# A change to a kernel

A Trainium2 kernel in Tile for eight cores. Each change is traced through the code before it is run; then its result is given, and at the end why.

## The inputs

From the reference program:

~~~python
kernel_name = 'mk_conv_preact_d2_conv_nchw16_c7ac28'
_drawn_inputs = setup_float32
def setup_float32(seed: int = 0):
    np.random.seed(seed)
    _w = jnp.asarray
    def _rec_inputs():
        import jax
        import jax.numpy as jnp
        _gk = jax.random.key(0)
        x = -0.000125 + 0.9999 * jax.random.normal(jax.random.fold_in(_gk, 1), (8, 16, 512, 512), jnp.float32)
        return x
    x = _rec_inputs()
    def _L0_conv_setup():
        import jax, jax.numpy as jnp
        import numpy as np
        from jax import lax
        K = 3
        P = 1
        _CONV_PAD = K - 1 - P
        def _rconv(a, w):
            return lax.conv_general_dilated(a, w, window_strides=(1, 1), padding=[(_CONV_PAD, _CONV_PAD), (_CONV_PAD, _CONV_PAD)], dimension_numbers=('NCHW', 'OIHW', 'NCHW'))
        key = jax.random.key(0)
        k1, k2, k3, k4, k5 = jax.random.split(key, 5)
        N, C_IN, C_OUT, H, W = (8, 16, 16, 512, 512)
        x = jax.random.normal(k1, (N, C_IN, H, W), dtype=jnp.float32)
        scale = 1.0 / np.sqrt(C_IN * K * K)
        w_real = jax.random.normal(k2, (C_IN, C_OUT, K, K), dtype=jnp.float32) * scale
        w_imag = jax.random.normal(k3, (C_IN, C_OUT, K, K), dtype=jnp.float32) * scale
        b_real = jax.random.normal(k4, (C_OUT,), dtype=jnp.float32) * scale
        b_imag = jax.random.normal(k5, (C_OUT,), dtype=jnp.float32) * scale
        return {'x': x, 'w_real': w_real, 'w_imag': w_imag, 'b_real': b_real, 'b_imag': b_imag}
    _L0_conv_all = _L0_conv_setup()
    _L0_conv_in = {k: v for k, v in _L0_conv_all.items() if k in ('w_real', 'w_imag', 'b_real', 'b_imag', )}
    del _L0_conv_all
    def _L1_conv_setup():
        import jax, jax.numpy as jnp
        import numpy as np
        from jax import lax
        KERNEL_SIZE = 15
        def _mean_filter(x, k):
            B, C, H, W = x.shape
            pad = k // 2
            kh = jnp.ones((1, 1, k, 1), x.dtype) / k
            kw = jnp.ones((1, 1, 1, k), x.dtype) / k
            xr = x.reshape(B * C, 1, H, W)
            y = lax.conv_general_dilated(xr, kh, (1, 1), [(pad, pad), (0, 0)])
            y = lax.conv_general_dilated(y, kw, (1, 1), [(0, 0), (pad, pad)])
            return y.reshape(B, C, H, W)
        key = jax.random.key(0)
        x = jax.random.normal(key, (8, 16, 512, 512), dtype=jnp.float32)
        return {'x': x}
    _L1_conv_all = _L1_conv_setup()
    _L1_conv_in = {k: v for k, v in _L1_conv_all.items() if k in ()}
    del _L1_conv_all
    return {
        "x": x,
        "L0_conv_w_real": _L0_conv_in["w_real"],
        "L0_conv_w_imag": _L0_conv_in["w_imag"],
        "L0_conv_b_real": _L0_conv_in["b_real"],
        "L0_conv_b_imag": _L0_conv_in["b_imag"],
    }
def setup_float32(seed=0):
    import zlib
    import numpy as np
    out = dict(_drawn_inputs(seed))
    spreads = {}
    factors = {'L0_conv_b_real': 200.0, 'L0_conv_b_imag': 200.0}
    for name, (base, spread) in spreads.items():
        noise = np.random.default_rng([zlib.crc32(name.encode()), seed]).standard_normal(out[name].shape)
        drawn = base * np.exp(spread * noise) if base else spread * noise
        out[name] = jnp.asarray(drawn.astype(out[name].dtype))
    for name, factor in factors.items():
        out[name] = (out[name] * factor).astype(out[name].dtype)
    return out
def setup_inputs():
    return {k: jnp.asarray(v).astype(jnp.bfloat16) for k, v in setup_float32(0).items()}
~~~

## The kernel

This version passes the check below.

~~~python
import ml_dtypes
import numpy as np
from concourse import bass, mybir
from concourse.libnrt import PhysicalAddress, get_dma_mask_from_physical, logical_to_physical_core_id
bf = mybir.dt.bfloat16
f32 = mybir.dt.float32
u16 = mybir.dt.uint16
ADD, SUB, MUL, POW = (mybir.AluOpType.add, mybir.AluOpType.subtract, mybir.AluOpType.mult, mybir.AluOpType.pow)
ACTF = mybir.ActivationFunctionType
IN_FLIGHT = 3
GROUPS = [list(range(8))]
H = 512
TH = 2 * np.pi / H
BOXR = 7
def tables():
    w = np.arange(256)
    kt = w.reshape(2, 128)
    Cf = np.zeros((128, 4, 2, 129))
    ve = 2 * np.arange(129)
    vo = 2 * np.arange(128) + 1
    for k in range(2):
        ang = TH * np.outer(kt[k], ve)
        Cf[:, k, 0, :] = np.cos(ang)
        Cf[:, k, 1, :] = -np.sin(ang)
        ang = TH * np.outer(kt[k], vo)
        Cf[:, 2 + k, 0, :128] = np.cos(ang)
        Cf[:, 2 + k, 1, :128] = -np.sin(ang)
    Cf[:, :, 1, 0][:, :2] = 0.0
    Cf[:, :2, 1, 128] = 0.0
    Ci = np.zeros((128, 2, 2, 256))
    a = np.arange(128)
    ang = TH * np.outer(2 * a, w)
    cw = np.where(a == 0, 1.0, 2.0)[:, None] / H
    Ci[:, 0, 0] = cw * np.cos(ang)
    Ci[:, 0, 1] = -2.0 / H * np.sin(ang)
    Ci[0, 0, 1] = ((-1.0) ** w) / H
    ang = TH * np.outer(2 * a + 1, w)
    Ci[:, 1, 0] = 2.0 / H * np.cos(ang)
    Ci[:, 1, 1] = -2.0 / H * np.sin(ang)
    ww = np.arange(H)
    Bf = (np.abs(ww[:, None] - ww[None, :]) <= BOXR).astype(float).reshape(4, 128, H)
    Bw = np.zeros((128, 4, 142))
    for k in range(4):
        lo, hi = max(0, 128 * k - 7), min(H, 128 * k + 135)
        Bw[:, k, :hi - lo] = Bf[k][:, lo:hi]
    Bh = np.zeros((128, 3, 128))
    for hin in range(121):
        for ho in range(114):
            Bh[hin, 0, ho] = abs(hin - ho) <= BOXR
    for hin in range(128):
        for ho in range(114):
            Bh[hin, 1, ho] = abs(hin - 7 - ho) <= BOXR
    for c in range(2):
        for hin in range(64):
            for ho in range(64):
                Bh[64 * c + hin, 2, 64 * c + ho] = abs(hin - ho) <= BOXR
    cs = np.zeros((8, 128, 2, 16))
    corr = np.zeros((8, 2, 2, 2, 16, 16, 2, 2, 16))
    Ms = np.zeros((8, 16, 8, 8, 3, 16))
    eye = np.eye(16)
    for r in range(8):
        for half in range(2):
            for g in range(16):
                for h2 in range(2):
                    th = TH * (64 * r + 32 * half + 2 * g + h2)
                    c, s = np.cos(th), np.sin(th)
                    for ri in range(2):
                        p0 = half * 64 + ri * 32 + h2 * 16
                        cs[r, p0:p0 + 16, 0, g] = c
                        cs[r, p0:p0 + 16, 1, g] = -s
                    for ro in range(2):
                        corr[r, half, 0, ro, :, g, ro, h2, :] = eye
                    corr[r, half, 1, 0, :, g, 0, h2, :] = c * eye
                    corr[r, half, 1, 1, :, g, 0, h2, :] = s * eye
                    corr[r, half, 1, 1, :, g, 1, h2, :] = c * eye
                    corr[r, half, 1, 0, :, g, 1, h2, :] = -s * eye
        for h8 in range(8):
            for t in range(8):
                th = TH * (64 * r + 8 * h8 + t)
                Ms[r, :, h8, t, 0, :] = eye
                Ms[r, :, h8, t, 1, :] = np.cos(th) * eye
                Ms[r, :, h8, t, 2, :] = np.sin(th) * eye
    p = np.arange(128)
    i = p % 16
    ri = (p // 32) % 2
    h2 = (p // 16) % 2
    mD = np.zeros((128, 2, 2))
    mO = np.zeros((128, 2, 2))
    mD[p, ri, h2] = 1.0
    mO[p, 1 - ri, h2] = np.where(ri == 0, 1.0, -1.0)
    I2 = np.zeros((128, 2, 2, 16))
    I2[p, ri, h2, i] = 1.0
    ind = (p[:, None] // 16 == i[None, :] // 2).astype(float)
    sel = np.zeros((8, 128, 128))
    for r in range(8):
        sel[r, 2 * r, :] = 1.0
    flag = np.zeros((8, 128, 1)); flag[0] = 1.0
    colm = np.zeros((128, 2))
    colm[:, 0] = 512.0 * (ri == 0)
    colm[:16, 1] = 512.0 * 512.0
    wcol = np.arange(H)
    cnt = np.minimum(wcol + BOXR, H - 1) - np.maximum(wcol - BOXR, 0) + 1
    edge = np.broadcast_to(15.0 - np.concatenate([cnt[:7], cnt[-7:]]), (128, 14))
    nCi = -Cf[:, :, 1, :]
    return dict(Cf=Cf.reshape(128, -1), Ci=Ci.reshape(128, -1), Bw=Bw.reshape(128, -1), Bh=Bh.reshape(128, -1),
                cs=cs.reshape(8, 128, 32), corr=corr.reshape(8, 128, 1024), Ms=Ms.reshape(8, 128, 384),
                mD=mD.reshape(128, 4), mO=mO.reshape(128, 4), I2=I2.reshape(128, 64), ind=ind, sel=sel, flag=flag,
                colm=colm, edge=edge, nCi=nCi.reshape(128, -1), eye=np.eye(128))
def input_shard_spec():
    return {"x": (None, None, ("core_a", "core_b", "hbm"), None)}
def kernel(tc, ins, outs):
    nc = tc.nc
    x, out = ins["x"], outs[0]
    wr_d, wi_d, br_d, bi_d = (ins["L0_conv_" + k] for k in ("w_real", "w_imag", "b_real", "b_imag"))
    NIMG = 8
    T = tables()
    def const_bf(key):
        return nc.inline_tensor(T[key].astype(ml_dtypes.bfloat16), name="tab_" + key)
    def const_f(key):
        return nc.inline_tensor(np.ascontiguousarray(T[key].astype(np.float32)), name="tab_" + key)
    pid = nc.sync.partition_id()
    recv = nc.dram_tensor("recv_out", [NIMG, 16, H, H], bf)
    from contextlib import ExitStack
    with ExitStack() as st:
        cp = st.enter_context(tc.sbuf_pool(name="consts", bufs=1))
        xp = st.enter_context(tc.sbuf_pool(name="xp", bufs=2))
        zp = st.enter_context(tc.sbuf_pool(name="zp", bufs=3))
        yp = st.enter_context(tc.sbuf_pool(name="yp", bufs=2))
        sp = st.enter_context(tc.sbuf_pool(name="sp", bufs=3))
        pbig = st.enter_context(tc.psum_pool(name="pbig", bufs=3))
        psml = st.enter_context(tc.psum_pool(name="psml", bufs=2))
        xns = {}
        def load_x(n):
            t_ = xp.tile([128, 8, H], bf, name="xn", bufs=3)
            nc.scalar.dma_start(out=t_[:].rearrange("p t w -> p (t w)"),
                                in_=x[n].rearrange("i h w -> (i h w)").rearrange("(p f) -> p f", p=128))
            xns[n] = t_
        load_x(0)
        def ld(key, shape, dt=bf, dyn=False):
            t_ = cp.tile(shape, dt, name="c_" + key)
            src = const_bf(key) if dt == bf else const_f(key)
            if dyn:
                nc.sync.dma_start(out=t_[:], in_=src[bass.ds(pid, 1)].rearrange("o p f -> (o p) f"))
            else:
                nc.sync.dma_start(out=t_[:], in_=src[:, :])
            return t_
        Ms = ld("Ms", [128, 384], dyn=True)
        eye = ld("eye", [128, 128])
        Cf = ld("Cf", [128, 4 * 2 * 129])
        wsr = cp.tile([128, 16, 9], bf, name="wsr")
        wsi = cp.tile([128, 16, 9], bf, name="wsi")
        for k in range(8):
            nc.sync.dma_start(out=wsr[16 * k:16 * k + 16], in_=wr_d.rearrange("i o a b -> i o (a b)"))
            nc.gpsimd.dma_start(out=wsi[16 * k:16 * k + 16], in_=wi_d.rearrange("i o a b -> i o (a b)"))
        cs = ld("cs", [128, 32], f32, dyn=True)
        mD = ld("mD", [128, 4], f32)
        mO = ld("mO", [128, 4], f32)
        ind = ld("ind", [128, 128], f32)
        colm = ld("colm", [128, 2], f32)
        I2 = ld("I2", [128, 64])
        nCi = ld("nCi", [128, 4 * 129])
        corr = ld("corr", [128, 1024], dyn=True)
        Ci = ld("Ci", [128, 1024])
        flag = ld("flag", [128, 1], f32, dyn=True)
        sel = ld("sel", [128, 128], f32, dyn=True)
        Bw = ld("Bw", [128, 4 * 142])
        Bh = ld("Bh", [128, 384])
        edge = ld("edge", [128, 14], f32)
        Cf4 = Cf[:].rearrange("p (k r v) -> p k r v", k=4, r=2)
        nCi3 = nCi[:].rearrange("p (k v) -> p k v", k=4)
        Ci4 = Ci[:].rearrange("p (a r w) -> p a r w", a=2, r=2)
        corr3 = corr[:].rearrange("p (g n) -> p g n", g=16)
        Bw3 = Bw[:].rearrange("p (k w) -> p k w", k=4)
        Bh3 = Bh[:].rearrange("p (v w) -> p v w", v=3)
        Ms3 = Ms[:].rearrange("p (t j) -> p t j", t=8)
        ones1 = cp.tile([128, 1], f32, name="ones1")
        nc.vector.memset(ones1[:], 1.0)
        ones128 = cp.tile([128, 128], f32, name="ones128")
        nc.vector.memset(ones128[:], 1.0)
        onerow = cp.tile([64, 128], bf, name="onerow")
        nc.vector.memset(onerow[:], 0.0)
        nc.vector.memset(onerow[0:1, :], 1.0)
        brow = cp.tile([64, 64], bf, name="brow")
        nc.vector.memset(brow[:], 0.0)
        nc.gpsimd.dma_start(out=brow[0:1, 0:16], in_=br_d[None, :])
        nc.gpsimd.dma_start(out=brow[0:1, 32:48], in_=bi_d[None, :])
        nc.vector.tensor_scalar(brow[:], brow[:], flag[0:64, 0:1], None, MUL)
        K = cp.tile([128, 16, 3, 64], bf, name="K")
        Wg = cp.tile([128, 3, 128], bf, name="Wg")
        def make_weights():
            comp = cp.tile([128, 6, 3, 16], f32, name="comp")
            for tap in range(3):
                def w_(s, ky):
                    return s[:, :, 3 * ky + 2 - tap]
                nc.vector.tensor_copy(comp[:, 0, tap, :], w_(wsr, 1))
                nc.vector.tensor_copy(comp[:, 1, tap, :], w_(wsi, 1))
                nc.vector.tensor_tensor(comp[:, 2, tap, :], w_(wsr, 0), w_(wsr, 2), ADD)
                nc.vector.tensor_tensor(comp[:, 3, tap, :], w_(wsi, 0), w_(wsi, 2), ADD)
                nc.vector.tensor_tensor(comp[:, 4, tap, :], w_(wsi, 2), w_(wsi, 0), SUB)
                nc.vector.tensor_tensor(comp[:, 5, tap, :], w_(wsr, 0), w_(wsr, 2), SUB)
            base = cp.tile([128, 3, 3, 4, 16], f32, name="wbase")
            tmpw = cp.tile([128, 12, 3, 16], f32, name="tmpw")
            for b in range(3):
                for n4 in range(4):
                    tw = tmpw[:, 4 * b + n4]
                    nc.vector.tensor_scalar(tw, comp[:, 2 * b + 1], mO[:, n4:n4 + 1], None, MUL)
                    nc.vector.scalar_tensor_tensor(base[:, b, :, n4, :], comp[:, 2 * b], mD[:, n4:n4 + 1], tw, MUL, ADD)
            basef = base[:].rearrange("p b t n o -> p b (t n o)")
            Kf = K[:].rearrange("p g t n -> p g (t n)")
            for g in range(16):
                tk = sp.tile([128, 192], f32, name="tk")
                nc.vector.scalar_tensor_tensor(tk[:], basef[:, 1], cs[:, g:g + 1], basef[:, 0], MUL, ADD)
                nc.vector.scalar_tensor_tensor(Kf[:, g], basef[:, 2], cs[:, 16 + g:17 + g], tk[:], MUL, ADD)
            nc.gpsimd.memset(Wg[:], 0.0)
            for c in range(4):
                j, ky = (1, 0) if c < 2 else (0, 2)
                rows = slice(32 * c, 32 * c + 16)
                for tap in range(3):
                    for ro in range(2):
                        if c % 2 == ro:
                            src, sg = wsr, -1.0 / 512
                        else:
                            src, sg = wsi, (1.0 if ro == 0 else -1.0) / 512
                        o0 = 32 * j + 16 * ro
                        nc.gpsimd.tensor_scalar(Wg[rows, tap, o0:o0 + 16], src[rows, :, 3 * ky + 2 - tap], sg, None, MUL)
            nc.gpsimd.tensor_copy(Wg[:, :, 64:128], Wg[:, :, 0:64])
        S = {}
        def evac(eng, out_, in_):
            if eng == "act":
                nc.scalar.copy(out_, in_)
            else:
                nc.vector.tensor_copy(out_, in_)
        def stage_a(n):
            xn = xns.pop(n)
            if n + 1 < NIMG:
                load_x(n + 1)
            pay = sp.tile([128, 196], u16, name="pay")
            payf = pay[:].bitcast(f32)
            junk = sp.tile([128, 8 * H], bf, name="junk", bufs=1)
            nc.scalar.activation(junk[:], xn[:].rearrange("p t w -> p (t w)"), ACTF.Square, accum_out=payf[:, 96:97])
            nc.vector.memset(payf[:, 97:98], 0.0)
            sd = xp.tile([128, 8, H], bf, name="sd", bufs=1)
            nc.vector.tensor_tensor(sd[:, :, 0:256], xn[:, :, 0:256], xn[:, :, 256:512], ADD)
            nc.vector.tensor_tensor(sd[:, :, 256:512], xn[:, :, 0:256], xn[:, :, 256:512], SUB)
            ps = psml.tile([128, 512], f32, name="sm")
            for k in range(4):
                for t in range(8):
                    nc.tensor.matmul(ps[:, 48 * k:48 * k + 48], lhsT=sd[:, t, 128 * k:128 * k + 128], rhs=Ms3[:, t, :],
                                     start=(t == 0), stop=(t == 7))
            nc.vector.tensor_copy(pay[:].bitcast(bf)[:, 0:192], ps[:, 0:192])
            r1 = sp.tile([128, 8, 196], u16, name="r1", bufs=2)
            with tc.collective(replica_groups=GROUPS, shared_outs=[r1[:]], sems=1, stream="st") as cc:
                inc = cc.remote_dma_broadcast_einops(r1[:], pay[:], remote_sem=cc.sems[0], repeat="R p f -> S p R f")
                cc.wait_inc(cc.sems[0], inc, acquire=[r1[:]])
            xT = xp.tile([128, 4, 1024], bf, name="xT", bufs=1)
            for tp in range(4):
                pt = psml.tile([128, 4, 256], bf, name="sm")
                for th in range(2):
                    for k in range(4):
                        nc.tensor.transpose(pt[:, k, 128 * th:128 * th + 128], sd[:, 2 * tp + th, 128 * k:128 * k + 128], eye[:])
                for th in range(2):
                    t = 2 * tp + th
                    nc.vector.tensor_copy(xT[:].rearrange("p k (h t i) -> p k h t i", h=8, t=8)[:, :, :, t, :],
                                          pt[:, :, 128 * th:128 * th + 128].rearrange("p k (i h) -> p k h i", i=16))
            Z = zp.tile([128, 16, 258], bf, name="Z", bufs=3)
            nc.gpsimd.memset(Z[:, :, 0:1], 0.0)
            for gp in range(8):
                pz = pbig.tile([128, 2, 512], f32, name="big")
                for gg in range(2):
                    g = 2 * gp + gg
                    for par in range(2):
                        c0, nn = (128, 129) if par == 0 else (0, 128)
                        for kk in range(2):
                            k = 2 * par + kk
                            for c in range(4):
                                half, ri = c // 2, c % 2
                                q0 = 32 * (half * 16 + g)
                                nc.tensor.matmul(pz[32 * c:32 * c + 32, gg, c0:c0 + nn], lhsT=xT[:, k, q0:q0 + 32],
                                                 rhs=Cf4[:, k, ri, 0:nn], start=(kk == 0), stop=(kk == 1),
                                                 tile_position=(0, 32 * c))
                evac("act", Z[:, 2 * gp:2 * gp + 2, 1:258], pz[:, :, 0:257])
            S[n] = dict(r1=r1, Z=Z)
        def stage_b(n):
            r1, Z = S[n]["r1"], S[n]["Z"]
            ss = sp.tile([128, 193], f32, name="ss", bufs=2)
            nc.vector.tensor_reduce(ss[:, 0:192], r1[:].bitcast(bf)[:, :, 0:192].rearrange("p r f -> p f r"), axis=mybir.AxisListType.X, op=ADD)
            nc.vector.tensor_reduce(ss[:, 192:193], r1[:].bitcast(f32)[:, :, 96:97].rearrange("p r f -> p f r"),
                                    axis=mybir.AxisListType.X, op=ADD)
            Sb = sp.tile([128, 4, 48], bf, name="Sb", bufs=2)
            nc.vector.tensor_copy(Sb[:], ss[:, 0:192])
            gsr = sp.tile([128, 8, 8, 2], f32, name="gsr", bufs=2)
            t16 = sp.tile([128, 8, 2], f32, name="t16", bufs=2)
            t8 = sp.tile([128, 8, 1], f32, name="t8", bufs=2)
            nc.vector.tensor_tensor(t16[:].rearrange("p a b -> p (a b)"), ss[:, 0:16], ss[:, 48:64], ADD)
            nc.vector.tensor_tensor(t8[:], t16[:, :, 0:1], t16[:, :, 1:2], ADD)
            nc.vector.tensor_copy(gsr[:], t8[:].unsqueeze(1).to_broadcast([128, 8, 8, 2]))
            pst = psml.tile([128, 512], f32, name="sm")
            nc.tensor.matmul(pst[:, 0:1], lhsT=gsr[:].rearrange("p a b c -> p (a b c)"), rhs=ones1[:], start=True, stop=True)
            nc.tensor.matmul(pst[:, 1:2], lhsT=ind[:], rhs=ss[:, 192:193], start=True, stop=True)
            v = sp.tile([128, 8], f32, name="v", bufs=3)
            nc.vector.tensor_scalar(v[:, 0:2], pst[:, 0:2], 1.0 / (2 * H * H), None, MUL)
            nc.vector.tensor_scalar(v[:, 2:3], v[:, 0:1], -1.0, None, MUL)
            nc.vector.scalar_tensor_tensor(v[:, 3:4], v[:, 0:1], v[:, 2:3], v[:, 1:2], MUL, ADD)
            nc.vector.tensor_scalar(v[:, 3:4], v[:, 3:4], 1e-5, None, ADD)
            nc.scalar.sqrt(v[:, 4:5], v[:, 3:4])
            nc.vector.reciprocal(v[:, 4:5], v[:, 4:5])
            rstd = v[:, 4:5]
            nc.vector.tensor_scalar(v[:, 5:7], colm[:], v[:, 0:1], None, MUL)
            nc.tensor.matmul(pst[:, 2:3], lhsT=sel[:], rhs=v[:, 0:1], start=True, stop=True)
            mg = sp.tile([128, 1], f32, name="mg", bufs=3)
            nc.vector.tensor_copy(mg[:], pst[:, 2:3])
            W = yp.tile([128, 16, 3, 64], bf, name="W", bufs=1)
            nc.vector.tensor_scalar(W[:].rearrange("p g t n -> p (g t n)"), K[:].rearrange("p g t n -> p (g t n)"), rstd, None, MUL)
            nc.vector.tensor_tensor(W[:, :, 1, :], W[:, :, 1, :], I2[:].unsqueeze(1).to_broadcast([128, 16, 64]), ADD)
            nc.vector.tensor_scalar(Z[:, :, 129:130], Z[:, :, 129:130], v[:, 5:6], None, SUB)
            pv = psml.tile([128, 512], f32, name="sm")
            nc.vector.memset(pv[:, 0:257], 0.0)
            for par in range(2):
                c0, nn = (128, 129) if par == 0 else (0, 128)
                for kk in range(2):
                    k = 2 * par + kk
                    a, z = (kk == 0), (kk == 1)
                    kw = dict(skip_group_check=True)
                    nc.tensor.matmul(pv[0:32, c0:c0 + nn], lhsT=Sb[:, k, 0:32], rhs=Cf4[:, k, 0, 0:nn], start=a, stop=z, tile_position=(0, 0), **kw)
                    nc.tensor.matmul(pv[32:64, c0:c0 + nn], lhsT=Sb[:, k, 0:32], rhs=Cf4[:, k, 1, 0:nn], start=a, stop=z, tile_position=(0, 32), **kw)
                    nc.tensor.matmul(pv[64:96, c0:c0 + nn], lhsT=Sb[:, k, 16:48], rhs=Cf4[:, k, 0, 0:nn], start=a, stop=False, tile_position=(0, 64), **kw)
                    nc.tensor.matmul(pv[96:128, c0:c0 + nn], lhsT=Sb[:, k, 16:48], rhs=Cf4[:, k, 1, 0:nn], start=a, stop=False, tile_position=(0, 96), **kw)
                    nc.tensor.matmul(pv[64:80, c0:c0 + nn], lhsT=Sb[:, k, 32:48], rhs=nCi3[:, k, 0:nn], start=False, stop=z, tile_position=(0, 64), **kw)
                    nc.tensor.matmul(pv[96:112, c0:c0 + nn], lhsT=Sb[:, k, 32:48], rhs=Cf4[:, k, 0, 0:nn], start=False, stop=z, tile_position=(0, 96), **kw)
            Sv = sp.tile([128, 258], bf, name="Sv", bufs=2)
            nc.vector.memset(Sv[:, 0:1], 0.0)
            nc.vector.tensor_scalar(Sv[:, 1:258], pv[:, 0:257], rstd, None, MUL)
            nc.vector.tensor_scalar(Sv[:, 129:130], pv[:, 128:129], v[:, 6:7], rstd, SUB, MUL)
            pg = psml.tile([128, 512], f32, name="sm")
            for vt, offs in ((0, (0, 129, 1)), (1, (129, 1, 130))):
                for tap in range(3):
                    nc.tensor.matmul(pg[:, 128 * vt:128 * vt + 128], lhsT=Wg[:, tap, :], rhs=Sv[:, offs[tap]:offs[tap] + 128],
                                     start=(tap == 0), stop=(tap == 2))
            nc.tensor.matmul(pg[:, 256:257], lhsT=Wg[:, 0, :], rhs=Sv[:, 128:129], start=True, stop=False)
            nc.tensor.matmul(pg[:, 256:257], lhsT=Wg[:, 1, :], rhs=Sv[:, 257:258], start=False, stop=True)
            G = sp.tile([128, 257], bf, name="G", bufs=2)
            nc.vector.tensor_copy(G[:], pg[:, 0:257])
            Y = yp.tile([128, 2, 16, 2, 64], bf, name="Y", bufs=1)
            for g4 in range(4):
                py = pbig.tile([128, 2, 512], f32, name="big")
                for gg in range(4):
                    g = 4 * g4 + gg
                    for vt, offs in ((0, (0, 129, 1)), (1, (129, 1, 130))):
                        o0 = gg * 128 + vt * 64
                        for tap in range(3):
                            for h in range(2):
                                r = slice(64 * h, 64 * h + 64)
                                nc.tensor.matmul(py[:, h, o0:o0 + 64], lhsT=Z[r, g, offs[tap]:offs[tap] + 128], rhs=W[r, g, tap, :],
                                                 start=(tap == 0), stop=False, tile_position=(64 * h, 0))
                        for h in range(2):
                            r = slice(64 * h, 64 * h + 64)
                            last = not (g == 0 and h == 0)
                            nc.tensor.matmul(py[:, h, o0:o0 + 64], lhsT=G[r, 128 * vt:128 * vt + 128], rhs=corr3[r, g, :],
                                             start=False, stop=last, tile_position=(64 * h, 0))
                            if not last:
                                nc.tensor.matmul(py[:, h, o0:o0 + 64], lhsT=onerow[:], rhs=brow[:], start=False, stop=True,
                                                 tile_position=(0, 0))
                evac("act", Y[:, :, 4 * g4:4 * g4 + 4].rearrange("p h g t n -> p h (g t n)"), py[:])
            pl = pbig.tile([128, 2, 512], f32, name="big")
            for g in range(16):
                o0 = 32 * g
                for h in range(2):
                    r = slice(64 * h, 64 * h + 64)
                    tp_ = (64 * h, 0)
                    last = not (g == 0 and h == 0)
                    nc.tensor.matmul(pl[0:1, h, o0:o0 + 32], lhsT=Z[r, g, 128:129], rhs=W[r, g, 0, 0:32], start=True, stop=False, tile_position=tp_)
                    nc.tensor.matmul(pl[0:1, h, o0:o0 + 32], lhsT=Z[r, g, 257:258], rhs=W[r, g, 1, 0:32], start=False, stop=False, tile_position=tp_)
                    nc.tensor.matmul(pl[0:1, h, o0:o0 + 32], lhsT=G[r, 256:257], rhs=corr3[r, g, 0:32], start=False, stop=last, tile_position=tp_)
                    if not last:
                        nc.tensor.matmul(pl[0:1, h, o0:o0 + 32], lhsT=onerow[:, 0:1], rhs=brow[:, 0:32], start=False, stop=True, tile_position=tp_)
            evac("act", Y[0:1, :, :, 0, 32:64], pl[0:1].rearrange("p h (g n) -> p h g n", g=16))
            X1 = yp.tile([128, 8, 4, 2, 64], bf, name="X1", bufs=2)
            for q in range(4):
                h, g0 = q // 2, 8 * (q % 2)
                pp = pbig.tile([128, 2, 512], f32, name="big")
                for wt in range(2):
                    for par in range(2):
                        for ri in range(2):
                            nc.tensor.matmul(pp[:, wt, 256 * par:256 * par + 256], lhsT=Ci4[:, par, ri, 128 * wt:128 * wt + 128],
                                             rhs=Y[:, h, g0:g0 + 8, par, 32 * ri:32 * ri + 32], start=(ri == 0), stop=(ri == 1))
                qs = sp.tile([128, 2, 256], bf, name="qs", bufs=2)
                evac("act", qs[:], pp[:, :, 256:512])
                for wt in range(2):
                    P_ = pp[:, wt, 0:256].rearrange("p (h c o) -> p c o h", h=16, c=8)
                    Q_ = qs[:, wt].rearrange("p (h c o) -> p c o h", h=16, c=8)
                    nc.vector.tensor_tensor(X1[:, :, wt, :, 16 * q:16 * q + 16], P_, Q_, ADD)
                    nc.vector.tensor_tensor(X1[:, :, 2 + wt, :, 16 * q:16 * q + 16], P_, Q_, SUB)
            r2 = yp.tile([128, 8, 512], bf, name="r2", bufs=2)
            with tc.collective(replica_groups=GROUPS, shared_outs=[r2[:]], sems=1, stream="a2a") as cc:
                inc = cc.remote_dma_broadcast_einops(r2[:], X1[:].rearrange("p c t o h -> p c (t o h)"), remote_sem=cc.sems[0],
                                                     rearrange="R p S f -> S p R f")
                cc.wait_inc(cc.sems[0], inc, acquire=[r2[:]])
            S[n] = dict(r2=r2, mg=mg)
        def stage_c(n):
            r2, mg = S[n]["r2"], S[n]["mg"]
            xr = xp.tile([128, 8, H], bf, name="xr", bufs=1)
            acc = sp.tile([128, 2], f32, name="acc", bufs=2)
            nc.vector.tensor_scalar(xr[:].rearrange("p k (r h) -> p k r h", r=8), r2[:].rearrange("p r (k h) -> p k r h", k=8),
                                    1.0, 0.0, MUL, ADD, accum_out=acc[:, 0:1])
            junk = sp.tile([128, 8 * H], bf, name="junk", bufs=1)
            nc.scalar.activation(junk[:], xr[:].rearrange("p k h -> p (k h)"), ACTF.Square, accum_out=acc[:, 1:2])
            pst = psml.tile([128, 512], f32, name="sm")
            nc.tensor.matmul(pst[:, 0:2], lhsT=ones128[:], rhs=acc[:], start=True, stop=True)
            v = sp.tile([128, 8], f32, name="v2", bufs=2)
            nc.vector.tensor_scalar(v[:, 0:2], pst[:, 0:2], 1.0 / (2 * H * H), None, MUL)
            nc.vector.tensor_scalar(v[:, 2:3], v[:, 0:1], -1.0, None, MUL)
            nc.vector.scalar_tensor_tensor(v[:, 3:4], v[:, 0:1], v[:, 2:3], v[:, 1:2], MUL, ADD)
            nc.vector.tensor_scalar(v[:, 3:4], v[:, 3:4], 1e-5, None, ADD)
            nc.scalar.sqrt(v[:, 4:5], v[:, 3:4])
            nc.vector.reciprocal(v[:, 4:5], v[:, 4:5])
            nc.vector.tensor_scalar(v[:, 5:6], v[:, 4:5], 1.0 / 225, None, MUL)
            nc.vector.tensor_scalar(v[:, 6:7], v[:, 5:6], v[:, 0:1], None, MUL)
            nc.vector.tensor_scalar(v[:, 7:8], v[:, 6:7], -15.0, None, MUL)
            ed = sp.tile([128, 14], f32, name="ed", bufs=2)
            nc.vector.tensor_scalar(ed[:], edge[:], v[:, 6:7], None, MUL)
            xk = xr[:].rearrange("p (t o) h -> p t o h", o=2)
            units = []
            for ch in range(2):
                for k in range(4):
                    lo = max(0, 114 * k - 7)
                    hi = 114 * k + 121
                    units.append(([(0, ch, lo, hi)], hi - lo, 114, 0 if k == 0 else 1, [(0, ch, 114 * k, 114 * k + 114)]))
            units.append(([(0, 0, 448, 512), (64, 1, 448, 512)], 128, 128, 2, [(0, 0, 448, 512), (64, 1, 448, 512)]))
            O = zp.tile([114, 8, H], bf, name="O", bufs=2)
            Ol = zp.tile([128, 1, H], bf, name="Ol", bufs=2)
            for u0 in range(0, 9, 2):
                us = units[u0:u0 + 2]
                px = pbig.tile([128, 2, 512], f32, name="big")
                xb = xp.tile([128, 2, H], bf, name="xb", bufs=3)
                for b, (lf, kk, m, var, rf) in enumerate(us):
                    for wt in range(4):
                        lo, hi = max(0, 128 * wt - 7), min(H, 128 * wt + 135)
                        cut = 128 * wt + 7 if wt else 0
                        for p0, ch, h0, h1 in lf:
                            rows, w_ = slice(p0, p0 + h1 - h0), xk[:, wt, ch, h0:h1]
                            if wt:
                                nc.tensor.matmul(px[rows, b, lo:cut], lhsT=w_, rhs=Bw3[:, wt, 0:cut - lo], start=False, stop=True,
                                                 skip_group_check=True)
                            nc.tensor.matmul(px[rows, b, cut:hi], lhsT=w_, rhs=Bw3[:, wt, cut - lo:hi - lo], start=True,
                                             stop=(wt == 3), skip_group_check=True)
                kmax = max(u[1] for u in us)
                if len({u[1] for u in us}) == 1:
                    parts = [(slice(0, len(us)), kmax)]
                else:
                    parts = [(slice(b, b + 1), u[1]) for b, u in enumerate(us)]
                for sl, kk in parts:
                    nc.scalar.activation(xb[0:kk, sl, :], px[0:kk, sl, :], ACTF.Identity, bias=v[0:kk, 7:8], scale=v[0:kk, 5:6])
                    nb = sl.stop - sl.start
                    for e0, c0 in ((0, 0), (7, H - 7)):
                        nc.gpsimd.tensor_tensor(xb[0:kk, sl, c0:c0 + 7], xb[0:kk, sl, c0:c0 + 7],
                                                ed[0:kk, e0:e0 + 7].unsqueeze(1).to_broadcast([kk, nb, 7]), ADD)
                po = pbig.tile([128, 2, 512], f32, name="big")
                for b, (lf, kk, m, var, rf) in enumerate(us):
                    nc.tensor.matmul(po[0:m, b, :], lhsT=Bh3[0:kk, var, 0:m], rhs=xb[0:kk, b, :], start=True, stop=False,
                                     skip_group_check=True)
                    for wt in range(4):
                        for p0, ch, h0, h1 in rf:
                            nc.tensor.matmul(po[p0:p0 + h1 - h0, b, 128 * wt:128 * wt + 128], lhsT=xk[:, wt, ch, h0:h1], rhs=eye[:],
                                             start=False, stop=(wt == 3), skip_group_check=True)
                if len(us) == 2:
                    nc.vector.tensor_scalar(O[:, u0:u0 + 2, :], po[0:114], mg[0:114, 0:1], None, ADD)
                else:
                    nc.vector.tensor_scalar(Ol[:, 0:1, :], po[:, 0:1], mg[:, 0:1], None, ADD)
            def main_rows(d, c0):
                return d[n, c0:c0 + 2, 0:456, :].rearrange("c (k p) w -> p c k w", p=114)
            O4 = O[:].rearrange("p (c k) w -> p c k w", c=2)
            with tc.collective(replica_groups=GROUPS, shared_outs=[recv[n]], sems=1, stream=f"out{n}") as cc:
                for arm in tc.SwitchCoreId([mybir.EngineType.Pool], n=128):
                    me = arm.logical % 8
                    base = arm.logical - me
                    phys = [logical_to_physical_core_id(base + r, arm.node_id_4, trn_type="TRN2") for r in range(8)]
                    if me == 0:
                        cc.wait_entry_barrier(synchronizes=[recv[n]])
                        cc.wait_inc(cc.sems[0], 3 * sum(bin(get_dma_mask_from_physical(q, phys[0])).count("1") for q in phys[1:]),
                                    acquire=[recv[n]])
                    else:
                        to = PhysicalAddress.from_phys(phys[0], node_id=arm.node_id_4)
                        kw = dict(remote_sem=cc.sems[0], pid=to.pnc, routing_id=to.rid,
                                  dma_engine_mask=get_dma_mask_from_physical(phys[me], phys[0]))
                        cc.remote_dma(main_rows(recv, 2 * me), O4, **kw)
                        for c in range(2):
                            cc.remote_dma(recv[n, 2 * me + c, 456:512, :], Ol[64 * c + 8:64 * c + 64, 0, :], **kw)
            with tc.If(pid == 0):
                sent = []
                def put(o_, i_):
                    d = nc.sync.dma_start(out=o_, in_=i_)
                    if len(sent) >= IN_FLIGHT:
                        tc.add_manual_dep(d.ins, sent[-IN_FLIGHT].ins.name,
                                          mybir.DependencyInfo(mybir.DependencyClass.Sync, mybir.DependencyReason.DATA),
                                          reason="few output stores in flight")
                    sent.append(d)
                for c in range(2):
                    put(out[n, c, 0:456, :].rearrange("(k p) w -> p k w", p=114), O4[:, c])
                    put(out[n, c, 456:512, :], Ol[64 * c + 8:64 * c + 64, 0, :])
                for c in range(2, 16):
                    put(out[n, c].rearrange("h w -> (h w)").rearrange("(p f) -> p f", p=128),
                        recv[n, c].rearrange("h w -> (h w)").rearrange("(p f) -> p f", p=128))
        stage_a(0)
        make_weights()
        stage_a(1)
        stage_b(0)
        for n in range(NIMG):
            if n + 2 < NIMG:
                stage_a(n + 2)
            if n + 1 < NIMG:
                stage_b(n + 1)
            stage_c(n)
~~~

## The check

Each version is built for the chip and then run in the instruction-level simulator with its race detector on. The run must end, and the outputs must be finite and agree with the reference within bounds. A version can fail by a data race, a semaphore race, a deadlock, NaN or inf, wrong values, a read of memory that it has not written, or a refusal by the build. The simulator fills memory that was never written with NaN and refuses most reads of bytes that still belong to an earlier tile. Tile gives a tile its slot at its first write; tiles of one tag take their slots in the order in which the code first writes them, while other ready work may be reordered; a deadlock over slots is found when the kernel is built.

## Change 1, to the kernel above

~~~diff
--- before.py
+++ after.py
@@ -56,7 +56,7 @@
                 Bh[64 * c + hin, 2, 64 * c + ho] = abs(hin - ho) <= BOXR
     cs = np.zeros((8, 128, 2, 16))
     corr = np.zeros((8, 2, 2, 2, 16, 16, 2, 2, 16))
-    Ms = np.zeros((8, 16, 8, 8, 3, 16))
+    Ms = np.zeros((8, 8, 16, 8, 3, 16))
     eye = np.eye(16)
     for r in range(8):
         for half in range(2):
@@ -76,10 +76,10 @@
                     corr[r, half, 1, 0, :, g, 1, h2, :] = -s * eye
         for h8 in range(8):
             for t in range(8):
-                th = TH * (64 * r + 8 * h8 + t)
-                Ms[r, :, h8, t, 0, :] = eye
-                Ms[r, :, h8, t, 1, :] = np.cos(th) * eye
-                Ms[r, :, h8, t, 2, :] = np.sin(th) * eye
+                th = TH * (64 * r + 8 * t + h8)
+                Ms[r, h8, :, t, 0, :] = eye
+                Ms[r, h8, :, t, 1, :] = np.cos(th) * eye
+                Ms[r, h8, :, t, 2, :] = np.sin(th) * eye
     p = np.arange(128)
     i = p % 16
     ri = (p // 32) % 2
@@ -90,7 +90,7 @@
     mO[p, 1 - ri, h2] = np.where(ri == 0, 1.0, -1.0)
     I2 = np.zeros((128, 2, 2, 16))
     I2[p, ri, h2, i] = 1.0
-    ind = (p[:, None] // 16 == i[None, :] // 2).astype(float)
+    ind = (i[:, None] // 2 == i[None, :] // 2).astype(float)
     sel = np.zeros((8, 128, 128))
     for r in range(8):
         sel[r, 2 * r, :] = 1.0
@@ -132,8 +132,9 @@
         xns = {}
         def load_x(n):
             t_ = xp.tile([128, 8, H], bf, name="xn", bufs=3)
-            nc.scalar.dma_start(out=t_[:].rearrange("p t w -> p (t w)"),
-                                in_=x[n].rearrange("i h w -> (i h w)").rearrange("(p f) -> p f", p=128))
+            for t in range(8):
+                eng = nc.sync if n == 0 and t % 2 else nc.scalar
+                eng.dma_start(out=t_[:, t, :], in_=x[n, :, 8 * t:8 * t + 8, :].rearrange("i h w -> h i w"))
             xns[n] = t_
         load_x(0)
         def ld(key, shape, dt=bf, dyn=False):
@@ -258,10 +259,7 @@
                 for th in range(2):
                     for k in range(4):
                         nc.tensor.transpose(pt[:, k, 128 * th:128 * th + 128], sd[:, 2 * tp + th, 128 * k:128 * k + 128], eye[:])
-                for th in range(2):
-                    t = 2 * tp + th
-                    nc.vector.tensor_copy(xT[:].rearrange("p k (h t i) -> p k h t i", h=8, t=8)[:, :, :, t, :],
-                                          pt[:, :, 128 * th:128 * th + 128].rearrange("p k (i h) -> p k h i", i=16))
+                evac("act" if tp % 2 else "dve", xT[:, :, 256 * tp:256 * tp + 256], pt[:])
             Z = zp.tile([128, 16, 258], bf, name="Z", bufs=3)
             nc.gpsimd.memset(Z[:, :, 0:1], 0.0)
             for gp in range(8):
@@ -278,7 +276,7 @@
                                 nc.tensor.matmul(pz[32 * c:32 * c + 32, gg, c0:c0 + nn], lhsT=xT[:, k, q0:q0 + 32],
                                                  rhs=Cf4[:, k, ri, 0:nn], start=(kk == 0), stop=(kk == 1),
                                                  tile_position=(0, 32 * c))
-                evac("act", Z[:, 2 * gp:2 * gp + 2, 1:258], pz[:, :, 0:257])
+                evac("act" if gp % 2 else "dve", Z[:, 2 * gp:2 * gp + 2, 1:258], pz[:, :, 0:257])
             S[n] = dict(r1=r1, Z=Z)
         def stage_b(n):
             r1, Z = S[n]["r1"], S[n]["Z"]
@@ -360,7 +358,7 @@
                             if not last:
                                 nc.tensor.matmul(py[:, h, o0:o0 + 64], lhsT=onerow[:], rhs=brow[:], start=False, stop=True,
                                                  tile_position=(0, 0))
-                evac("act", Y[:, :, 4 * g4:4 * g4 + 4].rearrange("p h g t n -> p h (g t n)"), py[:])
+                evac("act" if g4 % 2 else "dve", Y[:, :, 4 * g4:4 * g4 + 4].rearrange("p h g t n -> p h (g t n)"), py[:])
             pl = pbig.tile([128, 2, 512], f32, name="big")
             for g in range(16):
                 o0 = 32 * g
@@ -383,11 +381,9 @@
                         for ri in range(2):
                             nc.tensor.matmul(pp[:, wt, 256 * par:256 * par + 256], lhsT=Ci4[:, par, ri, 128 * wt:128 * wt + 128],
                                              rhs=Y[:, h, g0:g0 + 8, par, 32 * ri:32 * ri + 32], start=(ri == 0), stop=(ri == 1))
-                qs = sp.tile([128, 2, 256], bf, name="qs", bufs=2)
-                evac("act", qs[:], pp[:, :, 256:512])
                 for wt in range(2):
                     P_ = pp[:, wt, 0:256].rearrange("p (h c o) -> p c o h", h=16, c=8)
-                    Q_ = qs[:, wt].rearrange("p (h c o) -> p c o h", h=16, c=8)
+                    Q_ = pp[:, wt, 256:512].rearrange("p (h c o) -> p c o h", h=16, c=8)
                     nc.vector.tensor_tensor(X1[:, :, wt, :, 16 * q:16 * q + 16], P_, Q_, ADD)
                     nc.vector.tensor_tensor(X1[:, :, 2 + wt, :, 16 * q:16 * q + 16], P_, Q_, SUB)
             r2 = yp.tile([128, 8, 512], bf, name="r2", bufs=2)
@@ -463,7 +459,10 @@
                             nc.tensor.matmul(po[p0:p0 + h1 - h0, b, 128 * wt:128 * wt + 128], lhsT=xk[:, wt, ch, h0:h1], rhs=eye[:],
                                              start=False, stop=(wt == 3), skip_group_check=True)
                 if len(us) == 2:
-                    nc.vector.tensor_scalar(O[:, u0:u0 + 2, :], po[0:114], mg[0:114, 0:1], None, ADD)
+                    if u0 % 4:
+                        nc.vector.tensor_scalar(O[:, u0:u0 + 2, :], po[0:114], mg[0:114, 0:1], None, ADD)
+                    else:
+                        nc.scalar.activation(O[:, u0:u0 + 2, :], po[0:114], ACTF.Identity, bias=mg[0:114, 0:1])
                 else:
                     nc.vector.tensor_scalar(Ol[:, 0:1, :], po[:, 0:1], mg[:, 0:1], None, ADD)
             def main_rows(d, c0):
~~~

### Trace

1. The diff, hunk by hunk.
 - `Ms` axes become (r, h8, i, t, 3, 16).
 - `th` uses `8 * t + h8`.
 - `ind` compares `i[:, None] // 2`.
 - `load_x` issues eight DMAs into tag `xn`, on scalar, or on sync for odd t of image 0.
 - The `xT` scatter becomes one `evac` per tp, reading `pt` (tag `sm`).
 - The `Z` evacuation alternates engines on `pz` (tag `big`).
 - The `Y` evacuation alternates engines on `py`.
 - Tile `qs` and its evacuation go, and `Q_` is now a view of `pp` in PSUM.
 - The `O` write alternates ScalarE and VectorE, with bias `mg`.

2. Load and tables. For t=0, `x[n, :, 0:8, :]` is [16, 8, 512], permuted to [8, 16, 512], which is 128 rows of 512. In order, row 16*h8+i lands on partition p=16*h8+i, and it holds channel i at local row h=8t+h8. t=3 covers rows 24..31 and t=7 covers 56..63, which is the end of the 64-row shard. All eight slices of `t_` are written, 8*512 elements per partition, before `Square` and the ADD/SUB read them. `Ms[r, h8, :, t]` flattens to the same partition order, with angle 64r+8t+h8. The matmuls contract p and t together, so `ps` holds the same sums as before. The destination is written as [128, 512] and the source as [8, 16, 512]. The element order agrees and the count is 65536 on both sides. Whether the DMA call accepts differing ranks is not shown by these lines, so this stays a small doubt.

3. Does `ind` still pair channels? Partition p now carries channel p%16, where it used to be p//16. Column m has i=m%16. Entry (p, m) is 1 when (p%16)//2 == (m%16)//2. Column 0 sums partitions 0, 1, 16, 17, ..., 112, 113, which are channels 0 and 1 over all eight h8. The old column 0 summed partitions 0..31, the same two channels. The divisor `1.0 / (2 * H * H)` still fits, so this closes.

4. Does `xT` keep its column order? `pt[:, k, 128*th + p]` has p=16*h8+i, and the copy puts it at 256*tp+128*th+16*h8+i = 16*(8t+h8)+i. For t=0, h8=1, i=2 that is column 18, local row 1. For t=7, h8=7, i=15 it is 1023. The old view `(h t i)` put row 8*h8+t at 128*h8+16*t+i, again 16*row+i. So `q0 = 32 * (half * 16 + g)` still selects two rows of 16 channels. Each tp writes 256 columns, and four of them fill all 1024. `pt` is 4*256*2 = 2048 bytes, one bank, written by all eight transposes before the read. Both engines may read bf16 from PSUM, and the output is SBUF. This closes on arithmetic.

5. Alternating engines.
 - For gp=0 VectorE takes Z groups 0,1, for gp=1 ScalarE takes 2,3, and gp=7 ends with ScalarE on 14,15. The slices are disjoint, and column 0 still comes from the `memset`.
 - For Y, g4=0 and 2 go to VectorE, 1 and 3 to ScalarE. The later write `Y[0:1, :, :, 0, 32:64]` overlaps the earlier ones, but it follows them in traced order on the same tile, so Tile adds the write-after-write edge.
 - Each evacuation reads one `big` tile of two banks that nobody else reads, and the next user of the slot waits for its release.
 - None of these instructions has a second PSUM operand, so they are legal.

6. The `O` write. u0=0 and 4 go to ScalarE, 2 and 6 to VectorE, and 8 takes the `Ol` branch. Slices 0:2, 2:4, 4:6 and 6:8 are all written. `Identity` with bias `mg[0:114, 0:1]` gives po+mg, the same sum as the VectorE ADD. `mg` was written in stage_b as f32 [128, 1]. The engine choice leaves the collective's read of `O4` ordered after all four writers by tile tracking. This closes.

7. `xn` slots. The tag keeps bufs=3 and 8 KiB per partition. The eight DMAs of one tile write disjoint t slices, and readers wait on all of them through the tile. The sync-queue DMAs exist only for n==0 and carry no transpose. No semaphore is managed by hand here.

8. The `qs` removal. Before, `evac("act", qs[:], pp[:, :, 256:512])` moved the odd part to SBUF, and the wait VectorE had on that copy goes with it. Now `P_ = pp[:, wt, 0:256]` and `Q_ = pp[:, wt, 256:512]`, both in the PSUM tile `pp` from `pbig`. Are the bytes written? Yes: par=1 matmuls fill 256..511 in each bank, with ri=0 starting and ri=1 stopping, and Tile orders the VectorE read after them. Shapes agree as well: h=16, c=8, o=2 gives 256.

9. Is the operand pair legal? `nc.vector.tensor_tensor(X1[...], P_, Q_, ADD)` takes two tensor inputs, both in PSUM, and the SUB does the same. The Trainium skill, on PSUM, states that a VectorE instruction may take at most one tensor input from PSUM, and that given two, the chip reads the second as zeros and reports no error. The exceptions are pointer scalars and the match-load pairs, and neither input here is one. In the passing code `Q_` was SBUF, so no instruction broke this limit; `scalar_tensor_tensor(v[:, 3:4], ...)` takes SBUF inputs and every `tensor_scalar` on PSUM has one tensor input.

10. Reach of step 9. q runs 0..3 and wt 0..1, two instructions each, so 16 per image and 128 over eight images, all unconditional. Were they to run as on the chip, P+0 and P-0 would be written to the two halves of X1. For w<256 the odd-frequency part would vanish, and the second half would repeat the first. The residual is added later from `xr`, which comes from the same X1, so the outputs would be plainly off, though finite.

11. Weighing. The layout, table and engine-balance hunks close. One fault is certain on every schedule: an operand pair that the hardware rule forbids. Checked as an operand rule, it stops the build before any value exists; let through, it gives finite wrong values. The rank difference in step 2 is a weaker doubt that would also end at the build. The forecast is a refusal by the build over the two PSUM inputs, with wrong values as the second possibility.

Verdict before the run: the build refuses it (chance of passing: 17 in 100).

### Result

The version was refused by the build.

~~~text
AssertionError: tensor_tensor: in0 and in1 cannot both be in PSUM; an instruction reads at most one non-scalar input from PSUM (copy one to SBUF first)
~~~

## Trying a fix

Step 9 found this fault: in the message, in0 is `P_` and in1 is `Q_`, both views of PSUM tile `pp`. The repair must put one in SBUF; the `qs` copy serves the ADD and the SUB of both `wt` values.

~~~diff
--- before.py
+++ after.py
@@ -382,7 +382,9 @@
                             nc.tensor.matmul(pp[:, wt, 256 * par:256 * par + 256], lhsT=Ci4[:, par, ri, 128 * wt:128 * wt + 128],
                                              rhs=Y[:, h, g0:g0 + 8, par, 32 * ri:32 * ri + 32], start=(ri == 0), stop=(ri == 1))
+                qs = sp.tile([128, 2, 256], bf, name="qs", bufs=2)
+                evac("act", qs[:], pp[:, :, 256:512])
                 for wt in range(2):
                     P_ = pp[:, wt, 0:256].rearrange("p (h c o) -> p c o h", h=16, c=8)
-                    Q_ = pp[:, wt, 256:512].rearrange("p (h c o) -> p c o h", h=16, c=8)
+                    Q_ = qs[:, wt].rearrange("p (h c o) -> p c o h", h=16, c=8)
                     nc.vector.tensor_tensor(X1[:, :, wt, :, 16 * q:16 * q + 16], P_, Q_, ADD)
                     nc.vector.tensor_tensor(X1[:, :, 2 + wt, :, 16 * q:16 * q + 16], P_, Q_, SUB)
~~~

Each ADD and SUB now reads one PSUM input and one SBUF input. The `qs` tag returns at its passing size, 2 slots of 1024 bytes per partition, and no other tile grew. The build had already traced `load_x` before it reached `stage_b`, so the rank doubt is small. The `O` write on ScalarE in `stage_c` was not yet reached, and a hidden race in the new loads or evacuations remains possible, but unlikely. Chance of passing: 89 in 100.

The patched version passed the check.

The run confirms that one SBUF operand for each ADD and SUB in `stage_b` is enough, and that the rest of the change builds and passes together; the patched version was not run on a chip. The patch cures the fault. It gives up one part of the change, the removal of `qs` and its ScalarE copy. No run tested the other hunks one by one.

## Why change 1 failed

The Trainium skill's PSUM page allows a VectorE instruction at most one tensor input from PSUM, and the builder asserts the same limit. Before the change, the ScalarE copy into `qs` kept to it: the odd-frequency half reached VectorE from SBUF, and only the even half was read from `pp`. The page gives the reason for care: where an instruction does take two, the hardware reads the second as zeros and reports no error.

On a chip. The build refuses this version, so no program exists and nothing reaches a chip.

The trace in hindsight. The forecast of a refusal by the build was right. Step 9 decided it, and the counts in step 10 hold. Step 3 is false about the old layout. The old load gave each partition 8 of a channel's 64 rows, so partition p carried channel p//8, not p//16, and the old column 0 of `ind` (p//16 == 0) summed partitions 0..15, not 0..31. Those are channels 0 and 1, so the step's conclusion that `ind` still pairs channels stands. The patched version keeps the other hunks, so the doubt in step 2 about DMA ranks is settled: that load builds and passes.

To carry over. When a change removes a copy out of PSUM, check each VectorE instruction that read the copy as a tensor input: if its other tensor input is also in PSUM, the instruction is not allowed (pointer scalars and the match-load pairs are the exceptions).
